# A change to a kernel

A Trainium2 kernel in raw Bass. Each change is traced through the code before it is run; then its result is given, and at the end why.

## The inputs

The reference program's inputs, by name, type and shape:

~~~text
x: float32 [6250, 128]
src: int32 [206250]
dst: int32 [206250]
edge_attr_128: float32 [206250, 128]
edge_attr_128_n2: float32 [206250, 128]
L0_gnn_W_lin: float32 [128, 128]
L0_gnn_W_gcn: float32 [128, 128]
L0_gnn_b_gcn: float32 [128]
L0_gnn_gamma: float32 [128]
L0_gnn_beta: float32 [128]
L1_gnn_Wq: float32 [128, 128]
L1_gnn_bq: float32 [128]
L1_gnn_Wk: float32 [128, 128]
L1_gnn_bk: float32 [128]
L1_gnn_Wv: float32 [128, 128]
L1_gnn_bv: float32 [128]
L1_gnn_Wo: float32 [128, 128]
L1_gnn_bo: float32 [128]
~~~

## The kernel

This version passes the check below. Parts that the changes do not touch are left out, as marked.

~~~python
from contextlib import ExitStack
import concourse.bass as bass
from concourse import mybir
F32 = mybir.dt.float32
I32 = mybir.dt.int32
BF16 = mybir.dt.bfloat16
ALU = mybir.AluOpType
ACT = mybir.ActivationFunctionType
AX_X = mybir.AxisListType.X
P = 128
D = 128
N = 6250
E = 206250
HEADS = 4
DH = D // HEADS
SCALE = float(DH) ** -0.5
EPS = 1e-5
TILES = -(-N // P)
NT = TILES + TILES % 2
SN = P // HEADS
PARTS = P // SN
STILES = -(-N // SN)
W = E // P
TAIL = E - W * P
USED = W + 1
COLS = 1616
SC = 8
GC = 4
GE = GC * P
RING = 4
SGC = 3
SGE = SGC * P
SRING = 6
# ... lines 34 to 37 left out
NGD = groups(TILES, GE, RING)
# ... lines 39 to 41 left out
PAD_KEY = P * P - 1
BIG = 2.0 ** 100
FLOOR = -1.0e29
SORTED_AT = E + GE
JUNK = (COLS - W) * P
NEXT_OUT_OF_ORDER = 63
LOADS_W = 13
HC = 16
HOT_STEPS = COLS // HC
# ... lines 51 to 73 stand in the diff
def apart(m, eng, sem, count):
    if not isinstance(count, int) or count > 0:
        eng.wait_ge(sem, count)
        eng.sem_inc(m["held"], 1)
def steps(eng, body, first, last, unroll):
    for u in range(unroll):
        body(first * unroll + u, u, first)
    with eng.Fori(first + 1, last - 1) as r:
        for u in range(unroll):
            body(r * unroll + u, u, r)
    for u in range(unroll):
        body((last - 1) * unroll + u, u, last - 1)
def rounds(eng, body, first, last, unroll):
    if first == 0:
        for u in range(unroll):
            body(u, u, 0)
    with eng.Fori(max(first, 1), last) as r:
        for u in range(unroll):
            body(r * unroll + u, u, r)
def registers(nc, engine, at):
    _, values = nc.values_load_multi_w_load_instructions(
        at[0], engines=[engine], min_val=0, max_val=at[1],
        skip_runtime_bounds_check_because="the program computes them, in range for any inputs")
    return values
def zero(i):
    return isinstance(i, int) and i == 0
# ... lines 100 to 106 left out
def column(ap, shape):
    return ap.rearrange("p (t a) -> p t a", a=1).to_broadcast(shape)
def row_of(ap, shape):
    return ap.rearrange("p (a d) -> p a d", a=1).to_broadcast(shape)
# ... lines 111 to 114 left out
def load(nc, m, sp):
    sp.wait_ge(m["paddings"], 1)
    dst, src = m["keys"]["dst"], m["keys"]["src"]
    for t, k, shift, loaded in ((m["raw"]["src"], src, 0, "src_loaded"), (m["raw"]["dst"], dst, 0, "keys_loaded"), (m["next"], dst, 1, "keys_loaded")):
        sp.dma_start(t[:, 0:W], k[shift:shift + P * W].rearrange("(p j) -> p j", j=W)).then_inc(m[loaded], 16)
        sp.dma_start(t[0:TAIL - shift, W:USED], k[shift + P * W:E].rearrange("(p a) -> p a", a=1)).then_inc(m[loaded], 16)
# ... lines 121 to 126 left out
    for n in ("b_gcn", "gamma", "beta", "bo"):
        sp.dma_start(m["w"][n][:, :], m["arg"][n].rearrange("(a d) -> a d", a=1).to_broadcast([P, D])).then_inc(m["w_loaded"], 16)
def constants(nc, m, pool):
    c = Chain(pool, m["pool_chain"])
    for t in (m["raw"]["dst"], m["next"], m["raw"]["src"]):
        pool.memset(t[:, :], PAD_KEY)
    pool.memset(m["xres"][:, N // P:NT, :], 0.0)
    pool.memset(m["cnt"][:, :], 0.0).then_inc(m["paddings"], 1)
# ... lines 135 to 150 stand in the diff
    c(pool.memset(m["before_b"][:, :], 1.0))
    pool.affine_select(out=m["before_b"][:, :], in_=m["before_b"][:, :], compare_op=ALU.is_gt, fill=0.0, base=0,
                       pattern=[[1, P]], channel_multiplier=-1)
    c(pool.memset(m["headmask"][:, :], 1.0))
# ... lines 155 to 157 left out
    pool.affine_select(out=m["ident"][:, :], in_=m["ident"][:, :], compare_op=ALU.not_equal, fill=1.0, base=0,
                       pattern=[[-1, P]], channel_multiplier=1)
    pool.affine_select(out=m["before"][:, :], in_=m["before"][:, :], compare_op=ALU.is_gt, fill=0.0, base=0,
                       pattern=[[1, P]], channel_multiplier=-1)
    c(pool.affine_select(out=m["out_b"][:, :], in_=m["out_b"][:, :], compare_op=ALU.not_equal, fill=-BIG, base=0,
                         pattern=[[-1, P]], channel_multiplier=1))
    c(pool.affine_select(out=m["headmask"][:, :], in_=m["headmask"][:, :], compare_op=ALU.is_ge, fill=0.0, base=0,
                         pattern=[[-DH, HEADS]], channel_multiplier=1))
    pool.affine_select(out=m["headmask"][:, :], in_=m["headmask"][:, :], compare_op=ALU.is_ge, fill=0.0, base=DH - 1,
                       pattern=[[DH, HEADS]], channel_multiplier=-1).then_inc(m["consts"], 1)
def normalise(nc, m, dve, c, src, centred, squares, turn):
    shape = [P, NT, D]
# ... lines 170 to 174 left out
    dve.tensor_scalar(m["var"][:, :], m["stat"][:, :], 1.0 / D, EPS, ALU.mult, ALU.add).then_inc(m["sqrt_asked"], 1)
# ... lines 176 to 181 left out
def tile_groups(dve, c, totals, gc, ng, ngi, first, end):
# ... lines 183 to 186 left out
    c(dve.tensor_scalar(ng, ng, float(-(-2 ** 13 // gc)), None, ALU.mult))
    c(dve.tensor_copy(ngi, ng))
    c(dve.tensor_scalar(ngi, ngi, 13, None, ALU.arith_shift_right))
    c(dve.tensor_copy(ng, ngi))
# ... lines 191 to 253 stand in the diff
        half = slice(k * HALF_TILES, (k + 1) * HALF_TILES)
        for values, to in ((end, 0), (step, 1)):
            c(dve.scalar_tensor_tensor(out=m["tot_s"][:, :], in0=values[:, half], scalar=1.0, in1=m["ident"][:, 0:HALF_TILES], op0=ALU.mult, op1=ALU.mult,
                                       accum_out=m["of_tile_s"][:, k, to:to + 1]))
        c(dve.tensor_scalar(m["steps_s"][:, k, :], m["ones"][:, :], m["of_tile_s"][:, k, 1:2], None, ALU.mult))
    c(dve.tensor_scalar(m["past_s"][:, 0, :], m["iota_s"][:, :], m["of_tile_s"][:, 0, 0:1], None, ALU.is_ge))
    dve.tensor_scalar(m["past_s"][:, 1, :], m["iota_s"][:, :], m["of_tile_s"][:, 1, 0:1], m["before"][:, HALF_TILES - 1:HALF_TILES], ALU.is_ge,
                      ALU.mult).then_inc(m["steps_s_ready"], 1)
# ... lines 262 to 264 left out
    for h in range(2):
        at = slice(h * HALF_NGS, (h + 1) * HALF_NGS)
# ... lines 267 to 270 left out
def first_block(nc, m):
    with nc.Block() as block:
        @block.sync
        def _(sp):
            load(nc, m, sp)
            sp.wait_ge(m["pairs_ready"], 1)
            sp.dma_start(in_partitions(m["table_d"][0:P * W, :]), m["pairs"][:, 0:W, :]).then_inc(m["pairs_stored"], 16)
            sp.dma_start(m["table_d"][P * W:E, :], m["pairs"][0:TAIL, W, :]).then_inc(m["pairs_stored"], 16)
            sp.dma_start(in_partitions(m["table_d"][E:E + GE, :]), m["empty"][:, 0:GE // P, :]).then_inc(m["pairs_stored"], 16)
            for j in range(SGC):
                sp.dma_start(in_partitions(m["table_s"][E + j * P:E + j * P + P, :]), m["pad_rows"][:, :, :]).then_inc(m["pairs_stored"], 16)
# ... lines 282 to 284 left out
            sp.wait_ge(m["pairs_stored"], 16 * (3 + SGC))
# ... lines 286 to 289 left out
        def _(dve):
# ... lines 291 to 296 left out
            dve.tensor_copy(m["pairs"][:, :, 1:2], m["raw"]["dst"][:, :].rearrange(one, a=1))
            dve.tensor_scalar(m["pairs"][:, :, 0:1], m["raw"]["src"][:, :].rearrange(one, a=1), float(NT * P - 1), None, ALU.min).then_inc(m["pairs_ready"], 1)
            c(dve.tensor_tensor(m["cum"][:, 0, :], m["next"][:, :], m["raw"]["dst"][:, :], ALU.is_lt))
            c(dve.tensor_reduce(m["cnt"][:, NEXT_OUT_OF_ORDER:NEXT_OUT_OF_ORDER + 1], m["cum"][:, 0, :], AX_X, ALU.add))
            whole, place = m["cum"][:, 0, :].bitcast(I32), m["cum"][:, 1, :]
            c(dve.tensor_scalar(whole, m["raw"]["dst"][:, :], P.bit_length() - 1, None, ALU.arith_shift_right))
            c(dve.tensor_copy(m["square"][:, :], whole))
            c(dve.tensor_scalar(whole, m["raw"]["dst"][:, :], P - 1, None, ALU.bitwise_and))
# ... lines 305 to 314 left out
            def one_hots(i, k):
                need(dve, m["deg_summed"], i - 1)
                for hot, keys, iota, n in ((m["hot_p"], place, m["iota_n"], P), (m["hot_t"], m["square"], m["iota_t"], NT)):
                    last = dve.tensor_tensor(hot[:, k, :, :], column(keys[:, bass.ds(i * HC, HC)], [P, HC, n]),
# ... lines 319 to 335 left out
            tile_groups(dve, c, m["bank"][1][:, 0:n], GC, ng, m["ngi"][:, 0:n], first, end)
# ... lines 337 to 344 left out
            c(dve.tensor_scalar(unsorted, m["bank"][1][:, NEXT_OUT_OF_ORDER:NEXT_OUT_OF_ORDER + 1], 1.0, None, ALU.min))
# ... lines 346 to 353 left out
            c(dve.tensor_scalar(m["steps"][:, :], m["ones"][:, :], m["of_tile"][:, 1:2], None, ALU.mult))
# ... lines 355 to 391 left out
        def _(pe):
# ... lines 393 to 404 left out
            def degrees(i, k):
                pe.wait_ge(m["deg_hot"], i + 1)
                for j in range(HC):
                    last = pe.matmul(m["bank"][7][:, 0:NT], m["hot_p"][:, k, j, :], m["hot_t"][:, k, j, :], start=zero(i) and j == 0, stop=True,
                                     skip_group_check=True)
                last.then_inc(m["deg_summed"], 1)
            def features(i, u, r):
                pe.wait_ge(m["h_ready"], i + 1)
                need(pe, m["hT_ready"], i - 1)
                pe.transpose(m["bank"][2 + u][:, 0:P], m["hs"][:, u, :], m["ident"][:, :]).then_inc(m["h_transposed"], 1)
# ... lines 415 to 423 left out
            pe.matmul(m["bank"][1][:, 0:64], m["ones"][:, :], m["cnt"][:, :], start=True, stop=True).then_inc(m["sums_d"], 1)
            pe.wait_ge(m["past_ready"], 1)
            pe.matmul(m["bank"][2][:, 0:NGD], m["steps"][:, :], m["past"][:, 0:NGD], start=True, stop=True)
            pe.matmul(m["bank"][3][:, 0:NGD], m["ones"][:, :], m["past"][:, 0:NGD], start=True, stop=True).then_inc(m["past_summed"], 1)
            pe.wait_ge(m["steps_s_ready"], 1)
            for h in range(2):
                at = slice(h * HALF_NGS, (h + 1) * HALF_NGS)
                for k in range(2):
                    pe.matmul(m["bank"][4 + h][:, 0:HALF_NGS], m["ones"][0:HALF_TILES, :], m["past_s"][0:HALF_TILES, k, at], start=(k == 0), stop=(k == 1))
                for k in range(2):
                    last = pe.matmul(m["bank"][6 - 6 * h][:, 0:HALF_NGS], m["steps_s"][0:HALF_TILES, k, :], m["past_s"][0:HALF_TILES, k, at],
# ... lines 435 to 548 stand in the diff
        for j in range(SC):
            pool.indirect_dma_start(out=table, out_offset=bass.IndirectOffsetOnAxis(ap=m["row_st"][:, u, j:j + 1], axis=0),
                                    in_=m["pair_st"][:, u, j, :], in_offset=None).then_inc(scattered[u], 16)
    rounds(pool, body, 0, COLS // SC // 2, 2)
    for u in range(2):
        pool.wait_ge(scattered[u], COLS // 2 * 16)
def stage(nc, m, sp, staged, scattered):
    def body(i, u, r):
        apart(m, sp, scattered[u], r * (16 * SC))
        sp.dma_start(m["row_st"][:, u, :], m["row"][:, bass.ds(i * SC, SC)]).then_inc(staged[u], 16)
        sp.dma_start(m["pair_st"][:, u, :, :], m["pairs"][:, bass.ds(i * SC, SC), :]).then_inc(staged[u], 16)
# ... lines 560 to 562 left out
def unsorted_block(nc, m):
    with nc.Block() as block:
        @block.sync
        def _(sp):
# ... lines 567 to 575 left out
        def _(pool):
            with pool.If(out_of_order(m, pool) > 0):
                pool.iota(m["row"][:, :].bitcast(F32), [[P, COLS]], base=SORTED_AT + NGD * GE + 1 - W * P, channel_multiplier=1,
                          allow_small_or_imprecise_dtypes=True).then_inc(m["junk_d"], 1)
# ... lines 580 to 587 left out
                    dve.tensor_scalar(mask, m["square"][:, :], m["iota_t"][:, bass.ds(b, 1)], 0.0, ALU.is_equal, ALU.add,
                                      accum_out=m["cnt"][:, bass.ds(b, 1)]).then_inc(m["part_counted"], 1)
# ... lines 590 to 593 left out
                c(dve.scalar_tensor_tensor(out=pos, in0=m["square"][:, :], scalar=float(TILES), in1=m["row"][:, :].bitcast(F32),
                                           op0=ALU.is_ge, op1=ALU.mult))
                with dve.Fori(0, TILES) as b:
                    dve.tensor_scalar(mask, m["square"][:, :], m["iota_t"][:, bass.ds(b, 1)], None, ALU.is_equal).then_inc(m["placed_d"], 1)
# ... lines 598 to 604 left out
                dve.tensor_scalar(m["row"][:, :], pos, -1.0, None, ALU.add).then_inc(m["rows_d"], 1)
# ... lines 606 to 611 left out
    at, = registers(nc, mybir.EngineType.SP, (m["at_d"][0:1, bass.ds(i, 1)], SORTED_AT + (NGD - 1) * GE))
    return in_partitions(m["table_d"][bass.ds(at, GE), :])
def one_hot(dve, out, iota, keys, first_node, shape, compare=ALU.is_equal):
# ... lines 615 to 618 left out
        pool.indirect_dma_start(out=rows[:, u, j, :], out_offset=None, in_=source,
                                in_offset=bass.IndirectOffsetOnAxis(ap=m["tab"][:, u, j, 0:1], axis=0)).then_inc(gathered[u], 16)
# ... lines 621 to 624 left out
            def body(i, u, r):
                slots = layer0_slots(nc, m, i)
                apart(m, sp, m["l0_hot"], i - (RING - 1))
                apart(m, sp, m["l0_gathered"][u], r * (16 * GC))
                sp.dma_start(m["tab"][:, u, :, :], slots).then_inc(m["l0_tab"][u], 16)
# ... lines 630 to 632 left out
            def body(i, u, r):
                need(pool, m["l0_summed"], i - (RING - 1))
                apart(m, pool, m["l0_tab"][u], r * 16 + 16)
                gather(m, pool, m["g_rows"], m["g_dram"], u, m["l0_gathered"])
# ... lines 637 to 652 left out
            def add(i, u, t):
                dve.wait_ge(m["l0_summed"], i + 1)
                need(dve, m["l0_added"], i)
                dve.tensor_tensor(m["acc"][:, bass.ds(t, 1), :], m["acc"][:, bass.ds(t, 1), :],
                                  row_of(m["bank"][u][:, 0:D], [P, 1, D]), ALU.add).then_inc(m["l0_added"], 1)
            def hot(i, u, r):
                dve.wait_ge(m["l0_tab"][u], r * 16 + 16)
                need(dve, m["l0_summed"], i - (RING - 1))
                one_hot(dve, m["hot"][:, u, :, :], row_of(m["iota_n"][:, :], [P, 1, P]), m["tab"][:, u, :, 1:2],
                        m["node_d"][:, bass.ds(i, 1)], [P, GC, P]).then_inc(m["l0_hot"], 1)
# ... lines 663 to 744 left out
    trK, scores, trE, sums = m["bank"][0:2], m["bank"][2:4], m["bank"][4:6], m["bank"][6:8]
# ... lines 746 to 759 left out
            def body(i, u, r):
                at, = registers(nc, mybir.EngineType.SP, (m["at_si"][0:1, bass.ds(i, 1)], E))
                t, = group_tiles(mybir.EngineType.SP, i, 1)
                apart(m, sp, m["l1_summed"], i - (SRING - 1))
                sp.dma_start(m["kv_rows"][:, u, :, :], in_partitions(m["table_s"][bass.ds(at, SGE), :])).then_inc(m["l1_loaded"][u], 16)
                apart(m, sp, m["max_ready"], i - (SRING - 1))
                sp.dma_start(m["G"][:, u, :], m["G_dram"][bass.ds(t * P, P), :]).then_inc(m["G_loaded"][u], 16)
# ... lines 767 to 781 left out
            def keys(i, u, r):
                pe.wait_ge(m["l1_loaded"][u], r * 16 + 16)
                need(pe, m["kT_ready"], i - 1)
                for j in range(SGC):
                    last = pe.transpose(trK[u % 2][:, j * P:(j + 1) * P], m["kv_rows"][:, u, j, 0:D], m["ident"][:, :])
                last.then_inc(m["k_transposed"], 1)
# ... lines 788 to 802 left out
                def body(i, u, r):
                    score(i, u, r)
                    if not (isinstance(i, int) and i == end - 1):
                        keys(i + 1, ring(u + 1), r if u < SRING - 1 else r + 1)
                    if not before(i, 1, first):
                        weights(i - 1, ring(u - 1))
                    if not before(i, 2, first):
                        add_up(i - 2, ring(u - 2))
# ... lines 811 to 818 left out
            def keys(i, u):
                act.wait_ge(m["k_transposed"], i + 1)
                need(act, m["scored"], i - 1)
                nc.scalar.copy(m["kT"][:, u % 2, :], trK[u % 2][:, 0:SGE]).then_inc(m["kT_ready"], 1)
# ... lines 823 to 834 left out
                def body(i, u, r):
                    if not (isinstance(i, int) and i == end - 1):
                        keys(i + 1, ring(u + 1))
                    if not before(i, 1, first):
                        weights(i - 1, ring(u - 1))
                    exponentials(i, u)
# ... lines 841 to 847 left out
            def hot(i, u, r):
                dve.wait_ge(m["l1_loaded"][u], r * 16 + 16)
                need(dve, m["scored"], i - (SRING - 1))
                one_hot(dve, m["others"][:, u, :, :], row_of(m["iota_h"][:, :], [P, 1, P]), m["kv_rows"][:, u, :, KEY_AT:KEY_AT + 1],
                        m["node_s"][:, bass.ds(i, 1)], [P, SGC, P], ALU.not_equal).then_inc(m["l1_hot"], 1)
# ... lines 853 to 869 left out
            def add(i, u, t):
                dve.wait_ge(m["decay_ready"], i + 1)
                need(dve, m["l1_added"], i)
                dve.wait_ge(m["l1_summed"], i + 1)
                agg = m["agg"][:, bass.ds(t, 1), :]
                dve.scalar_tensor_tensor(out=agg, in0=agg, scalar=m["decay"][:, u:u + 1], in1=row_of(sums[u % 2][:, 0:VW], [P, 1, VW]),
                                         op0=ALU.mult, op1=ALU.add).then_inc(m["l1_added"], 1)
            def part(first, last):
                end = last * SRING
                def body(i, u, r):
                    if u == 0 and before(i, 2, first):
                        tiles.update(enumerate(group_tiles(mybir.EngineType.DVE, i, SRING)))
                    elif u == 0:
                        tiles.update(enumerate(group_tiles(mybir.EngineType.DVE, i - 2, SRING + 2), -2))
                    maxima(i, u, r, tiles[u])
                    if not (isinstance(i, int) and i >= end - 2):
                        hot(i + 2, ring(u + 2), r if u < SRING - 2 else r + 1)
                    if not before(i, 2, first):
                        add(i - 2, ring(u - 2), tiles[u - 2])
# ... lines 889 to 896 left out
def output_block(nc, m):
# ... lines 898 to 904 left out
    with nc.Block() as block:
# ... lines 906 to 916 left out
            def add(i, u):
                dve.wait_ge(m["o_summed"], i + 1)
                xr = m["xres"][:, bass.ds(i, 1), :]
                dve.tensor_tensor(xr, xr, row_of(outs[u][:, 0:D], [P, 1, D]), ALU.add).then_inc(m["o_added"], 1)
# ... lines 921 to 924 left out
        def _(act):
            def copies(i, u):
# ... lines 927 to 931 left out
                nc.scalar.copy(m["has"][:, u, :], trH[u][0:1, 0:P]).then_inc(m["aT_ready"], 1)
            tiles_of_nodes(act, copies)
        @block.tensor
        def _(pe):
            def body(i, u):
                pe.wait_ge(m["y_ready"], i + 1)
                need(pe, m["aT_ready"], i - 1)
                for q in range(PARTS):
                    pe.transpose(trA[u][:, q * P:(q + 1) * P], m["y"][:, u, q, 0:D], m["ident"][:, :])
                    last = pe.matmul(trH[u][0:1, q * SN:(q + 1) * SN], m["y"][:, u, q, D:VW], m["ident"][:, 0:SN], start=True, stop=True)
                last.then_inc(m["a_transposed"], 1)
                if not zero(i):
                    outputs(i - 1, 1 - u)
# ... lines 945 to 953 left out
        def _(sp):
            sp.wait_ge(m["o_added"], TILES)
# ... lines 956 to 958 left out
SEMAPHORES = """
    held paddings consts src_loaded keys_loaded x_loaded w_loaded emptied_d pool_chain dve_chain unsorted_chain
    sqrt_asked sqrt_done pairs_ready pairs_stored counted_d sums_d w_transposed wT_ready w12_summed w12_ready
# ... lines 962 to 968 stand in the diff
    wo_masked wvo_summed wvo_ready rows_ready l1_hot k_transposed kT_ready scored reduced maxing dropped shifted max_ready
    decay_ready exp_ready e_transposed eT_ready l1_summed l1_added y_ready a_transposed aT_ready o_summed o_added out_stored
""".split()
# ... lines 972 to 974 left out
def gnn_kernel(nc, x, src, dst, kv, W_lin, W_gcn, b_gcn, gamma, beta, Wq, bq, Wk, bk, Wv, bv, Wo, bo, out):
# ... lines 976 to 979 left out
    m["table_s"] = nc.dram_tensor("table_s", (E + SGE, ROW), F32).ap()
    m["g_dram"] = nc.dram_tensor("g_dram", (NT * P, D), F32).ap()
    m["G_dram"] = nc.dram_tensor("G_dram", (NT * PARTS * P, P + 1), F32).ap()
    with ExitStack() as whole:
        def place(stack, name, shape, dt=F32):
            return stack.enter_context(nc.sbuf_tensor(name, shape, dt))
        for name in SEMAPHORES:
# ... lines 987 to 993 stand in the diff
                ("wkT", [P, D], F32), ("xres", [P, NT, D], F32), ("mx", [P, STILES], F32), ("hT", [P, 2, P], F32),
                ("tab", [P, RING, GC, 2], I32),
                ("at_si", [P, NGS], I32), ("tile_si", [P, NGS], I32), ("node_s", [P, NGS], F32)):
            m[name] = place(whole, name, shape, dt)
        m["w"] = {n: place(whole, f"w_{n}", [P, D if n not in ("bq", "bk", "bv") else 1]) for n in m["arg"]}
        with ExitStack() as front:
            small = ("stat", "mean", "var", "std", "rstd", "deg", "dinv")
# ... lines 1001 to 1011 stand in the diff
                    ("end", [P, 64], F32), ("adj", [P, 64], F32), ("step", [P, 64], F32), ("tot", [P, 64], F32),
                    ("ngi", [P, STILES], I32), ("first_s", [P, STILES], F32),
                    ("end_s", [P, STILES], F32), ("past", [P, NGD], F32),
                    ("at_f", [P, NGD], F32), ("at_d", [P, NGD], I32), ("tile_d", [P, NGD], F32), ("tile_di", [P, NGD], I32),
# ... lines 1016 to 1031 stand in the diff
                m["next"] = m["cum"][:, 1, :].bitcast(I32)
                m["empty"] = m["g_rows"][:, :, :, :].rearrange("p u c d -> p (u c d)")[:, 0:2 * EMPTY].bitcast(I32).rearrange("p (j w) -> p j w", w=2)
                m["hot"] = m["work"][:, 0:RING * GC, :].rearrange("p (u c) n -> p u c n", u=RING)
                m["past_s"] = m["scratch"][:, 2 * COLS:2 * COLS + 2 * NGS].rearrange("p (k i) -> p k i", k=2)
                m["at_sf"] = m["scratch"][:, 2 * COLS + 2 * NGS:2 * COLS + 3 * NGS]
# ... lines 1037 to 1044 stand in the diff
                layer0_block(nc, m)
            for name, shape, dt in (("qm", [P, 2, PARTS, HEADS, SN], F32), ("gst", [P, 2, PARTS, P + 1], F32)):
                m[name] = place(front, name, shape, dt)
            nodes_block(nc, m)
# ... lines 1049 to 1078 left out
~~~

## The check

Each version is built for the chip and then run in the instruction-level simulator with its race detector on. The run must end, and the outputs must be finite and agree with the reference within bounds. A version can fail by a data race, a semaphore race, a deadlock, NaN or inf, wrong values, a read of memory that it has not written, or a refusal by the build. The simulator fills memory that was never written with NaN and refuses most reads of bytes that still belong to an earlier tile.

## Change 1, to the kernel above

~~~diff
--- before.py
+++ after.py
@@ -51,23 +51,25 @@
 ROW = 272
 ONE_AT = 2 * D
 KEY_AT = 2 * D + 1
-BC = 4
+STREAMS = 8
 KRING = 3
-BODIES = (W - W % BC) // (2 * BC)
-HALF = BODIES * BC
-BODY = 2 * BC
-ORDERED = 4
+STEPS = -(-USED // STREAMS)
+SHORT = STREAMS - (USED - (STEPS - 1) * STREAMS)
+LANES = STILES * STREAMS
+RANK_BANKS = 4
+LANES_BANK = LANES // RANK_BANKS
 HIS, LOS = 13, 16
 LO_BITS = LOS.bit_length() - 1
 SN_BITS = SN.bit_length() - 1
 HG = 6
-HSTEP = HALF // 2
 HM, HN = HG * HIS, HG * LOS
 HALF_TILES = STILES // 2
 HALF_NGS = NGS // 2
 assert USED <= COLS and COLS % (2 * SC) == 0 and COLS % HC == 0 and HOT_STEPS == 2 * NT + 1 and PAD_KEY // P >= TILES
-assert STILES == PARTS * TILES and BODIES % KRING == 0 and USED == 2 * HALF + BC and HSTEP % HG == 0
+assert STILES == PARTS * TILES and LANES % RANK_BANKS == 0 and LANES_BANK <= 512 and STREAMS % 2 == 0 and HN * STREAMS <= 1024
 assert HIS * LOS >= STILES and HM <= P and HALF_TILES * 2 == STILES and HALF_NGS * 2 == NGS and HALF_NGS <= 512
+def stream(s):
+    return s * (STEPS - 1) + max(s - SHORT, 0), STEPS - (s < SHORT)
 def need(eng, sem, count):
     if not isinstance(count, int) or count > 0:
         eng.wait_ge(sem, count)
@@ -135,16 +137,16 @@
     pool.memset(m["ones"][:, :], 1.0)
     pool.memset(m["empty"][:, :, 0:1], 0)
     pool.memset(m["empty"][:, :, 1:2], PAD_KEY)
-    for t in ("iota_d", "iota_s", "iota_n", "iota_t", "iota_b"):
+    for t in ("iota_d", "iota_s", "iota_n", "iota_t"):
         pool.iota(m[t][:, :], [[1, m[t].shape[1]]], base=0, channel_multiplier=0, allow_small_or_imprecise_dtypes=True)
     pool.iota(m["iota_h"][:, :], [[0, HEADS], [1, SN]], base=0, channel_multiplier=0, allow_small_or_imprecise_dtypes=True)
     c(pool.memset(m["pad_rows"][:, :, :], 0.0))
     pool.memset(m["pad_rows"][:, :, KEY_AT:KEY_AT + 1], float(PAD_KEY))
-    c(pool.memset(m["same"][:, :], 1.0))
-    c(pool.affine_select(out=m["same"][:, :], in_=m["same"][:, :], compare_op=ALU.is_ge, fill=0.0, base=0,
-                         pattern=[[-HIS, HG]], channel_multiplier=1))
-    pool.affine_select(out=m["same"][:, :], in_=m["same"][:, :], compare_op=ALU.is_ge, fill=0.0, base=HIS - 1,
-                       pattern=[[HIS, HG]], channel_multiplier=-1)
+    c(pool.memset(m["same"][:, :, :], 1.0))
+    c(pool.affine_select(out=m["same"][:, :, :], in_=m["same"][:, :, :], compare_op=ALU.is_ge, fill=0.0, base=0,
+                         pattern=[[0, STREAMS // 2], [-HIS, HG]], channel_multiplier=1))
+    pool.affine_select(out=m["same"][:, :, :], in_=m["same"][:, :, :], compare_op=ALU.is_ge, fill=0.0, base=HIS - 1,
+                       pattern=[[0, STREAMS // 2], [HIS, HG]], channel_multiplier=-1)
     c(pool.memset(m["not_before"][:, :], 1.0))
     pool.affine_select(out=m["not_before"][:, :], in_=m["not_before"][:, :], compare_op=ALU.is_ge, fill=0.0, base=0,
                        pattern=[[-1, P]], channel_multiplier=1)
@@ -191,63 +193,72 @@
     c(dve.memset(first, 0.0))
     c(dve.tensor_tensor_scan(end, ng, first, 0.0, ALU.add, ALU.add))
     c(dve.tensor_tensor(first, end, ng, ALU.subtract))
-def counted_columns(q):
-    return (q * HSTEP, HSTEP, q // 2, q % 2 == 0) if q < 4 else (2 * HALF, HG, 1, False)
 def source_counts(nc, m, dve, c):
-    whole, f = m["cum"][:, 0, :].bitcast(I32), m["cum"][:, 1, :]
+    whole, tiles = m["cum"][:, 0, :].bitcast(I32), m["cum"][:, 1, :]
     c(dve.tensor_scalar(whole, m["raw"]["src"][:, :], SN_BITS + LO_BITS, None, ALU.arith_shift_right))
     c(dve.tensor_copy(m["square"][:, :], whole))
     c(dve.tensor_scalar(whole, m["raw"]["src"][:, :], SN_BITS, None, ALU.arith_shift_right))
-    c(dve.tensor_copy(m["tile_of"][:, :], whole))
+    c(dve.tensor_copy(tiles, whole))
     c(dve.tensor_scalar(whole, whole, LOS - 1, None, ALU.bitwise_and))
     c(dve.tensor_copy(m["mask"][:, :], whole))
+    c(dve.memset(m["keys_t"][:, STEPS - 1, :], float(PAD_KEY)))
+    for first, end in ((0, SHORT), (SHORT, STREAMS)):
+        at, n = stream(first)
+        dve.tensor_copy(m["keys_t"][:, 0:n, first:end], tiles[:, at:at + (end - first) * n].rearrange("p (s i) -> p i s", i=n))
     c(dve.tensor_reduce(m["delta"][:, :], m["ident"][0:HM, 0:HM].rearrange("p (c h) -> p h c", h=HIS), AX_X, ALU.add))
-    for q in range(5):
-        first, n, half, _ = counted_columns(q)
+    for q in range(STREAMS):
+        first, n = stream(q)
         k = q % 2
         need(dve, m["src_hot_read"], q - 1)
         dve.tensor_tensor(m["hot_hi"][k][:, 0:n, :], column(m["square"][:, first:first + n], [P, n, HIS]),
                           row_of(m["iota_n"][:, 0:HIS], [P, n, HIS]), ALU.is_equal)
         dve.tensor_tensor(m["hot_lo"][k][:, 0:n, :], column(m["mask"][:, first:first + n], [P, n, LOS]),
                           row_of(m["iota_n"][:, 0:LOS], [P, n, LOS]), ALU.is_equal).then_inc(m["src_hot"], 1)
-    dve.wait_ge(m["src_hot_read"], 5)
+    half = STREAMS // 2
     for h in range(2):
-        c(dve.tensor_tensor(m["own"][:, :, :], m["bank"][2 + h][0:HM, 0:HN].rearrange("p (c l) -> p c l", l=LOS),
-                            column(m["same"][0:HM, :], [HM, HG, LOS]), ALU.mult))
-        c(dve.tensor_reduce(m["own_lo"][:, :], m["own"][:, :, :].rearrange("p c l -> p l c"), AX_X, ALU.add))
-        dve.tensor_tensor(m["spread"][:, h, :, :], row_of(m["own_lo"][:, :], [HM, HIS, LOS]), column(m["delta"][:, :], [HM, HIS, LOS]),
-                          ALU.mult).then_inc(m["spread_ready"], 1)
-        dve.wait_ge(m["spread_ready"], h + 1)
+        dve.wait_ge(m["src_hot_read"], half * (h + 1))
+        c(dve.tensor_tensor(m["own"][:, h, :, :, :].rearrange("p s c l -> p (s c) l"),
+                            m["bank"][2 + h][0:HM, 0:half * HN].rearrange("p (x l) -> p x l", l=LOS),
+                            column(m["same"][0:HM, :, :].rearrange("p s c -> p (s c)"), [HM, half * HG, LOS]), ALU.mult))
+    c(dve.tensor_reduce(m["own_lo"][:, :, :], m["own"][:, :, :, :, :].rearrange("p h s c l -> p (h s) l c"), AX_X, ALU.add))
+    shape = [HM, STREAMS, HIS, LOS]
+    dve.tensor_tensor(m["spread"][:, :, :, :], m["own_lo"][:, :, :].rearrange("p s (a l) -> p s a l", a=1).to_broadcast(shape),
+                      m["delta"][:, :].rearrange("p (a h b) -> p a h b", a=1, b=1).to_broadcast(shape), ALU.mult).then_inc(m["spread_ready"], 1)
     dve.wait_ge(m["src_counted"], 1)
-    n = STILES
-    half, total, start = m["cnt_s"][:, 0, :], m["cnt_s"][:, 1, :], m["row_base"][:, 0, :]
-    c(dve.tensor_copy(half, m["bank"][4][:, 0:n]))
-    c(dve.tensor_tensor(total, half, m["bank"][5][:, 0:n], ALU.add))
+    n, base, total = STILES, m["row_base"], m["cnt_s"][:, :]
+    def counts(q):
+        return m["bank"][4 + q // 2][:, q % 2 * HIS * LOS:q % 2 * HIS * LOS + n]
+    c(dve.memset(base[:, 0, :], 0.0))
+    for q in range(STREAMS):
+        c(dve.tensor_tensor(base[:, q + 1, :] if q < STREAMS - 1 else total, base[:, q, :], counts(q), ALU.add))
     c(dve.memset(m["end_s"][:, :], 0.0))
-    c(dve.tensor_tensor_scan(start, total, m["end_s"][:, :], 0.0, ALU.add, ALU.add))
-    c(dve.tensor_tensor(start, start, total, ALU.subtract))
-    dve.tensor_tensor(m["row_base"][:, 1, :], start, half, ALU.add).then_inc(m["row_base_ready"], 1)
+    c(dve.tensor_tensor_scan(m["start_s"][:, :], total, m["end_s"][:, :], 0.0, ALU.add, ALU.add))
+    c(dve.tensor_tensor(m["start_s"][:, :], m["start_s"][:, :], total, ALU.subtract))
+    dve.tensor_tensor(base[:, :, :], base[:, :, :], row_of(m["start_s"][:, :], [P, STREAMS, n]), ALU.add).then_inc(m["row_base_ready"], 1)
 def count_sources(nc, m, pe):
-    for q in range(5):
-        _, n, half, fresh = counted_columns(q)
-        k = q % 2
+    half = STREAMS // 2
+    for q in range(STREAMS):
+        _, n = stream(q)
+        k, at = q % 2, q % half * HN
         pe.wait_ge(m["src_hot"], q + 1)
         for g in range(0, n, HG):
-            last = pe.matmul(m["bank"][2 + half][0:HM, 0:HN], m["hot_hi"][k][:, g:g + HG, :].rearrange("p c h -> p (c h)"),
-                             m["hot_lo"][k][:, g:g + HG, :].rearrange("p c l -> p (c l)"), start=(fresh and g == 0), stop=True, skip_group_check=True)
+            j = min(HG, n - g)
+            last = pe.matmul(m["bank"][2 + q // half][0:j * HIS, at:at + j * LOS], m["hot_hi"][k][:, g:g + j, :].rearrange("p c h -> p (c h)"),
+                             m["hot_lo"][k][:, g:g + j, :].rearrange("p c l -> p (c l)"), start=(q % half == 0 and g == 0), stop=True, skip_group_check=True)
         last.then_inc(m["src_hot_read"], 1)
-    pe.wait_ge(m["spread_ready"], 2)
-    for h in range(2):
-        last = pe.matmul(m["bank"][4 + h][:, 0:HIS * LOS], m["ones"][0:HM, :], m["spread"][:, h, :, :].rearrange("p h l -> p (h l)"),
+    pe.wait_ge(m["spread_ready"], 1)
+    for q in range(0, STREAMS, 2):
+        last = pe.matmul(m["bank"][4 + q // 2][:, 0:2 * HIS * LOS], m["ones"][0:HM, :], m["spread"][:, q:q + 2, :, :].rearrange("p s h l -> p (s h l)"),
                          start=True, stop=True)
     last.then_inc(m["src_counted"], 1)
+    pe.wait_ge(m["row_base_ready"], 1)
 def group_lists(nc, m, dve, c):
     n = STILES
     first, end, adj, step = m["first_s"][:, :], m["end_s"][:, :], m["adj_s"][:, :], m["step_s"][:, :]
     dve.wait_ge(m["row_base_ready"], 1)
-    tile_groups(dve, c, m["cnt_s"][:, 1, :], SGC, step, m["ngi"][:, 0:n], first, end)
+    tile_groups(dve, c, m["cnt_s"][:, :], SGC, step, m["ngi"][:, 0:n], first, end)
     c(dve.tensor_copy(m["used_i"][:, :], m["end_s"][:, n - 1:n]))
-    c(dve.scalar_tensor_tensor(out=adj, in0=first, scalar=-float(SGE), in1=m["row_base"][:, 0, :], op0=ALU.mult, op1=ALU.add))
+    c(dve.scalar_tensor_tensor(out=adj, in0=first, scalar=-float(SGE), in1=m["start_s"][:, :], op0=ALU.mult, op1=ALU.add))
     c(dve.memset(step, 0.0))
     c(dve.tensor_tensor(step[:, 0:n - 1], adj[:, 1:n], adj[:, 0:n - 1], ALU.subtract))
     for k in range(2):
@@ -435,114 +446,99 @@
                                      start=(k == 0), stop=(k == 1))
             last.then_inc(m["lists_summed"], 1)
 def sort_block(nc, m):
-    def load(nc, m, sp, i, u):
-        for s in range(2):
-            rows = m["kv"][0:P * W, :].rearrange("(p j) w -> p j w", j=W)[:, bass.ds(i * BC + s * HALF, BC), :]
-            sp.dma_start(m["ring"][:, u, s * BC:(s + 1) * BC, 0:2 * D], rows).then_inc(m["rows_loaded"][u], 16)
-    def last_of(i):
-        return isinstance(i, int) and i == BODIES - 1
+    def columns(i):
+        return STREAMS if i < STEPS - 1 else STREAMS - SHORT
+    def slots(i):
+        return range(STREAMS - columns(i), STREAMS)
+    sent_before = [sum(16 * columns(j) for j in range(i % KRING, i, KRING)) for i in range(STEPS + KRING)]
+    loads = [1 + (i < STEPS - 1) if i < STEPS - 1 else 2 for i in range(STEPS)]
+    loaded_by = [sum(16 * loads[j] for j in range(i % KRING, i + 1, KRING)) for i in range(STEPS)]
     with nc.Block() as block:
         @block.sync
         def _(sp):
-            def body(i, u, r):
-                apart(m, sp, m["rows_sent"][u], r * (16 * BODY))
-                load(nc, m, sp, i, u)
-            rounds(sp, body, 0, BODIES // KRING, KRING)
-            apart(m, sp, m["rows_sent"][0], BODIES // KRING * (16 * BODY))
-            rows = m["kv"][0:P * W, :].rearrange("(p j) w -> p j w", j=W)[:, 2 * HALF:W, :]
-            sp.dma_start(m["ring"][:, 0, BC:2 * BC - 1, 0:2 * D], rows).then_inc(m["rows_loaded"][0], 16)
-            sp.dma_start(m["ring"][0:TAIL, 0, 2 * BC - 1, 0:2 * D], m["kv"][P * W:E, :]).then_inc(m["rows_loaded"][0], 16)
+            rows = m["kv"][0:P * W, :].rearrange("(p j) w -> p j w", j=W)
+            for i in range(STEPS):
+                u = i % KRING
+                need(sp, m["rows_sent"][u], sent_before[i])
+                if i < STEPS - 1:
+                    for first, end in ((0, SHORT), (SHORT, STREAMS)):
+                        at, n = stream(first)
+                        here = rows[:, at:min(at + (end - first) * n, W), :]
+                        if first == 0:
+                            sp.dma_start(m["ring"][:, u, first:end, 0:2 * D], here.rearrange("p (s i) w -> p s i w", i=n)[:, :, i, :]).then_inc(m["rows_loaded"][u], 16)
+                        else:
+                            sp.dma_start(m["ring"][:, u, first:end, 0:2 * D], rows[:, at + i:at + i + (end - first - 1) * n + 1:n, :]).then_inc(m["rows_loaded"][u], 16)
+                else:
+                    at, n = stream(SHORT)
+                    sp.dma_start(m["ring"][:, u, SHORT:STREAMS - 1, 0:2 * D], rows[:, at + i:at + i + (STREAMS - SHORT - 2) * n + 1:n, :]).then_inc(m["rows_loaded"][u], 16)
+                    sp.dma_start(m["ring"][0:TAIL, u, STREAMS - 1, 0:2 * D], m["kv"][P * W:E, :]).then_inc(m["rows_loaded"][u], 16)
         @block.scalar
         def _(act):
-            def keys(u, first, s):
-                return nc.scalar.copy(m["ring"][:, u, s * BC:(s + 1) * BC, KEY_AT:KEY_AT + 1],
-                                      m["raw"]["src"][:, bass.ds(first, BC)].rearrange("p (c a) -> p c a", a=1))
             act.wait_ge(m["ones_ready"], 1)
-            def body(i, u, r):
-                apart(m, act, m["rows_sent"][u], r * (16 * BODY))
-                keys(u, i * BC, 0)
-                keys(u, i * BC + HALF, 1).then_inc(m["keys_ready"], 1)
-            rounds(act, body, 0, BODIES // KRING, KRING)
-            apart(m, act, m["rows_sent"][0], BODIES // KRING * (16 * BODY))
-            keys(0, 2 * HALF, 1).then_inc(m["keys_ready"], 1)
+            for i in range(STEPS):
+                u = i % KRING
+                need(act, m["rows_sent"][u], sent_before[i])
+                for first, end in ((0, SHORT), (SHORT, STREAMS)):
+                    at, n = stream(first)
+                    if i < n:
+                        last = nc.scalar.copy(m["ring"][:, u, first:end, KEY_AT:KEY_AT + 1],
+                                              m["raw"]["src"][:, at:at + (end - first) * n].rearrange("p (s i) -> p s i", i=n)[:, :, i:i + 1])
+                last.then_inc(m["keys_ready"], 1)
         @block.gpsimd
         def _(pool):
+            pool.iota(m["ruler"][:, :].rearrange("p (t s) -> p t s", s=STREAMS), [[1, STILES], [0, STREAMS]], base=0, channel_multiplier=0,
+                      allow_small_or_imprecise_dtypes=True).then_inc(m["ruler_ready"], 1)
             pool.memset(m["ring"][:, :, :, ONE_AT:], 1.0).then_inc(m["ones_ready"], 1)
             pool.wait_ge(m["ones_ready"], 1)
-            def send(u, k, n):
-                pool.indirect_dma_start(out=m["table_s"], out_offset=bass.IndirectOffsetOnAxis(ap=m["place"][0:n, u, k:k + 1], axis=0),
-                                        in_=m["ring"][0:n, u, k, :], in_offset=None).then_inc(m["rows_sent"][u], 16)
-            def body(i, u, r):
+            for i in range(STEPS):
+                u = i % KRING
                 pool.wait_ge(m["places_ready"], i + 1)
                 pool.wait_ge(m["keys_ready"], i + 1)
-                apart(m, pool, m["rows_loaded"][u], r * 32 + 32)
-                for k in range(BODY):
-                    send(u, k, P)
-            rounds(pool, body, 0, BODIES // KRING, KRING)
-            pool.wait_ge(m["places_ready"], BODIES + 1)
-            pool.wait_ge(m["keys_ready"], BODIES + 1)
-            apart(m, pool, m["rows_loaded"][0], BODIES // KRING * 32 + 32)
-            for k in range(BC, BODY):
-                send(0, k, P if k < BODY - 1 else TAIL)
-            for u in range(KRING):
-                pool.wait_ge(m["rows_sent"][u], BODIES // KRING * (16 * BODY) + (16 * BC if u == 0 else 0))
+                pool.wait_ge(m["rows_loaded"][u], loaded_by[i])
+                for k in slots(i):
+                    n = TAIL if i == STEPS - 1 and k == STREAMS - 1 else P
+                    pool.indirect_dma_start(out=m["table_s"], out_offset=bass.IndirectOffsetOnAxis(ap=m["place"][0:n, u, k:k + 1], axis=0),
+                                            in_=m["ring"][0:n, u, k, :], in_offset=None).then_inc(m["rows_sent"][u], 16)
+            for i in range(STEPS, STEPS + KRING):
+                pool.wait_ge(m["rows_sent"][i % KRING], sent_before[i])
         @block.vector
         def _(dve):
-            def hot(n, k, column):
-                need(dve, m["counted"], n - (ORDERED - 1))
-                dve.tensor_scalar(m["among"][:, k, :], m["iota_b"][:, :], m["tile_of"][:, bass.ds(column, 1)], None,
-                                  ALU.is_equal).then_inc(m["hot_ready"], 1)
-            def select(n, k, bank, u, slot):
-                dve.wait_ge(m["ranked"], n + 1)
-                dve.scalar_tensor_tensor(out=m["picked"][:, k % 2, :], in0=m["bank"][bank][:, 0:STILES], scalar=1.0, in1=m["among"][:, k, :],
-                                         op0=ALU.mult, op1=ALU.mult, accum_out=m["place_f"][:, u, slot:slot + 1]).then_inc(m["selected"], 1)
-            def body(i, u, r):
-                for k in range(BODY):
-                    c, s = k // 2, k % 2
-                    if k < BODY - 2:
-                        hot(i * BODY + k + 2, (k + 2) % ORDERED, i * BC + c + 1 + s * HALF)
-                    elif not last_of(i):
-                        hot(i * BODY + k + 2, (k + 2) % ORDERED, i * BC + BC + s * HALF)
-                    else:
-                        hot(i * BODY + k + 2, (k + 2) % ORDERED, 2 * HALF + s)
-                    select(i * BODY + k, k % ORDERED, s, u, s * BC + c)
-                dve.wait_ge(m["selected"], i * BODY + BODY)
-                apart(m, dve, m["rows_sent"][u], r * (16 * BODY))
-                dve.tensor_copy(m["place"][:, u, :], m["place_f"][:, u, :]).then_inc(m["places_ready"], 1)
-            for s in range(2):
-                hot(s, s, s * HALF)
-            steps(dve, body, 0, BODIES // KRING, KRING)
-            for t in range(BC):
-                n = BODIES * BODY + t
-                if t >= 2:
-                    hot(n, n % ORDERED, 2 * HALF + t)
-                select(n, n % ORDERED, 1, 0, BC + t)
-            dve.wait_ge(m["selected"], BODIES * BODY + BC)
-            apart(m, dve, m["rows_sent"][0], BODIES // KRING * (16 * BODY))
-            dve.tensor_copy(m["place"][:, 0, BC:BODY], m["place_f"][:, 0, BC:BODY]).then_inc(m["places_ready"], 1)
+            def hot(i):
+                need(dve, m["counted"], i - 1)
+                dve.tensor_tensor(m["among"][:, i % 2, :].rearrange("p (t s) -> p t s", s=STREAMS),
+                                  m["ruler"][:, :].rearrange("p (t s) -> p t s", s=STREAMS),
+                                  row_of(m["keys_t"][:, i, :], [P, STILES, STREAMS]), ALU.is_equal).then_inc(m["hot_ready"], 1)
+            dve.wait_ge(m["ruler_ready"], 1)
+            hot(0)
+            for i in range(STEPS):
+                if i < STEPS - 1:
+                    hot(i + 1)
+                dve.wait_ge(m["ranked"], i + 1)
+                dve.tensor_tensor(m["products"][:, :].rearrange("p (b x) -> p b x", b=RANK_BANKS), m["banks"][:, 0:RANK_BANKS, 0:LANES_BANK],
+                                  m["among"][:, i % 2, :].rearrange("p (b x) -> p b x", b=RANK_BANKS), ALU.mult).then_inc(m["selected"], 1)
+                need(dve, m["rows_sent"][i % KRING], sent_before[i])
+                dve.wait_ge(m["selected"], i + 1)
+                with nc.allow_low_precision(reason="sums of one whole number below 2 ** 18 and zeros"):
+                    dve.tensor_reduce(m["place"][:, i % KRING, :], m["products"][:, :].rearrange("p (t s) -> p s t", s=STREAMS), AX_X,
+                                      ALU.add).then_inc(m["places_ready"], 1)
         @block.tensor
         def _(pe):
-            for s in range(2):
-                pe.matmul(m["bank"][s][:, 0:STILES], m["ident"][:, :], m["row_base"][:, s, :], start=True, stop=True)
-            def rank(n, k, s):
-                pe.wait_ge(m["hot_ready"], n + 1)
-                pe.matmul(m["bank"][s][:, 0:STILES], m["before_b"][:, :], m["among"][:, k, :], start=False, stop=True,
-                          skip_group_check=True).then_inc(m["ranked"], 1)
-            def count(n, k, s):
-                pe.wait_ge(m["selected"], n + 1)
-                pe.matmul(m["bank"][s][:, 0:STILES], m["not_before"][:, :], m["among"][:, k, :], start=False, stop=True,
-                          skip_group_check=True).then_inc(m["counted"], 1)
-            def body(i, u, r):
-                for k in range(BODY):
-                    rank(i * BODY + k, k % ORDERED, k % 2)
-                    if k > 0 or not zero(i):
-                        count(i * BODY + k - 1, (k - 1) % ORDERED, (k - 1) % 2)
-            rounds(pe, body, 0, BODIES // KRING, KRING)
-            count(BODIES * BODY - 1, (BODIES * BODY - 1) % ORDERED, 1)
-            for t in range(BC):
-                n = BODIES * BODY + t
-                rank(n, n % ORDERED, 1)
-                count(n, n % ORDERED, 1)
+            base = m["row_base"][:, :, :].rearrange("p s t -> p t s")
+            tiles = LANES_BANK // STREAMS
+            for b in range(RANK_BANKS):
+                pe.matmul(m["banks"][:, b, 0:LANES_BANK], m["ident"][:, :], base[:, b * tiles:(b + 1) * tiles, :], start=True, stop=True)
+            def add(i, b, weights):
+                return pe.matmul(m["banks"][:, b, 0:LANES_BANK], weights[:, :], m["among"][:, i % 2, b * LANES_BANK:(b + 1) * LANES_BANK],
+                                 start=False, stop=True, skip_group_check=True)
+            for i in range(STEPS):
+                pe.wait_ge(m["hot_ready"], i + 1)
+                for b in range(RANK_BANKS):
+                    last = add(i, b, m["before_b"])
+                last.then_inc(m["ranked"], 1)
+                pe.wait_ge(m["selected"], i + 1)
+                for b in range(RANK_BANKS):
+                    last = add(i, b, m["not_before"])
+                last.then_inc(m["counted"], 1)
 def scatter(nc, m, pool, table, staged, scattered):
     def body(i, u, r):
         apart(m, pool, staged[u], r * 32 + 32)
@@ -962,7 +958,7 @@
     h_ready h_transposed hT_ready hw_summed hw_read junk_d placed_d rows_d
     deg_hot deg_summed deg_ready deg_root g_ready g_stored norm_ready
     src_hot src_hot_read spread_ready src_counted row_base_ready steps_s_ready lists_summed
-    hot_ready ranked selected counted places_ready keys_ready ones_ready
+    hot_ready ranked selected counted places_ready keys_ready ones_ready ruler_ready
     past_ready past_summed part_counted part_summed
     l0_hot l0_summed l0_added
     h2_ready h2_transposed h2T_ready q_summed q_ready G_summed G_copied G_ready
@@ -987,7 +983,8 @@
             m[name] = whole.enter_context(nc.semaphore(name))
         for name, n in SEMAPHORE_RINGS.items():
             m[name] = [whole.enter_context(nc.semaphore(f"{name}{i}")) for i in range(n)]
-        m["bank"] = [whole.enter_context(nc.psum_tensor(f"bank{i}", [P, 512], F32)) for i in range(8)]
+        m["banks"] = whole.enter_context(nc.psum_tensor("bank", [P, 8, 512], F32))
+        m["bank"] = [m["banks"][:, i, :] for i in range(8)]
         for name, shape, dt in (
                 ("ident", [P, P], F32), ("ones", [P, P], F32), ("iota_n", [P, P], F32), ("iota_h", [P, P], F32), ("headmask", [P, HEADS], F32),
                 ("out_b", [P, P], BF16), ("wvo", [P, HEADS * D], F32), ("bvo", [1, D], F32), ("used_i", [P, 1], I32),
@@ -1001,11 +998,12 @@
             for name, shape, dt in (
                     *((n, [P, NT], F32) for n in small), ("flags", [P, 4], F32), ("flags_i", [P, 1], I32),
                     ("qscale", [P, HEADS], F32), ("qbias", [P, HEADS], F32), ("of_tile", [P, 2], F32), ("steps", [P, P], F32),
-                    ("iota_b", [P, STILES], F32), ("before_b", [P, P], BF16), ("not_before", [P, P], BF16), ("same", [P, HG], F32),
-                    ("delta", [HM, HIS], F32), ("own", [HM, HG, LOS], F32), ("own_lo", [HM, LOS], F32), ("spread", [HM, 2, HIS, LOS], F32),
-                    ("cnt_s", [P, 2, STILES], F32), ("row_base", [P, 2, STILES], F32), ("adj_s", [P, STILES], F32), ("step_s", [P, STILES], F32),
+                    ("before_b", [P, P], BF16), ("not_before", [P, P], BF16), ("same", [P, STREAMS // 2, HG], F32),
+                    ("delta", [HM, HIS], F32), ("own_lo", [HM, STREAMS, LOS], F32),
+                    ("cnt_s", [P, STILES], F32), ("start_s", [P, STILES], F32), ("row_base", [P, STREAMS, STILES], F32), ("keys_t", [P, STEPS, STREAMS], BF16),
+                    ("adj_s", [P, STILES], F32), ("step_s", [P, STILES], F32),
                     ("tot_s", [P, HALF_TILES], F32), ("of_tile_s", [P, 2, 2], F32), ("steps_s", [P, 2, P], F32),
-                    ("place_f", [P, KRING, BODY], F32), ("place", [P, KRING, BODY], I32),
+                    ("place", [P, KRING, STREAMS], I32),
                     ("before", [P, P], F32), ("wvT", [P, D], F32), ("wo_heads", [P, HEADS, D], F32), ("w_linT", [P, D], F32), ("w12", [P, D], F32), ("hs", [P, 2, D], F32),
                     ("iota_d", [P, NGD], F32), ("iota_s", [P, NGS], F32), ("iota_t", [P, NT], F32),
                     ("cnt", [P, 64], F32), ("ng", [P, 64], F32), ("first_d", [P, 64], F32), ("base_d", [P, 64], F32),
@@ -1016,16 +1014,15 @@
                     ("node_d", [P, NGD], F32),
                     ("row_st", [P, 2, SC], I32), ("pair_st", [P, 2, SC, 2], I32),
                     ("work", [P, NT, D], F32), ("acc", [P, NT, D], F32),
-                    ("tile_of", [P, COLS], F32), ("pairs", [P, COLS, 2], I32)):
+                    ("pairs", [P, COLS, 2], I32)):
                 m[name] = place(front, name, shape, dt)
             with ExitStack() as sorting:
                 for name, shape, dt in (
-                        ("square", [P, COLS], F32), ("scratch", [P, max(KRING * BODY * ROW, 4 * COLS)], F32), ("pad_rows", [P, 1, ROW], F32),
-                        ("among", [P, ORDERED, STILES], BF16), ("picked", [P, 2, STILES], BF16),
+                        ("square", [P, COLS], F32), ("scratch", [P, max(KRING * STREAMS * ROW, 4 * COLS)], F32), ("pad_rows", [P, 1, ROW], F32),
                         ("g_rows", [P, RING, GC, D], F32)):
                     m[name] = place(sorting, name, shape, dt)
                 m["raw"] = {k: place(sorting, f"raw_{k}", [P, COLS], I32) for k in ("dst", "src")}
-                m["ring"] = m["scratch"][:, 0:KRING * BODY * ROW].rearrange("p (u c w) -> p u c w", u=KRING, c=BODY)
+                m["ring"] = m["scratch"][:, 0:KRING * STREAMS * ROW].rearrange("p (u c w) -> p u c w", u=KRING, c=STREAMS)
                 m["mask"] = m["scratch"][:, 0:COLS]
                 m["row"] = m["scratch"][:, COLS:2 * COLS].bitcast(I32)
                 m["cum"] = m["scratch"][:, 2 * COLS:4 * COLS].rearrange("p (k j) -> p k j", k=2)
@@ -1037,8 +1034,14 @@
                 m["hot_p"] = m["scratch"][:, 0:HC * P].bitcast(BF16).rearrange("p (k c n) -> p k c n", k=2, c=HC)
                 m["hot_t"] = m["scratch"][:, HC * P:HC * (P + NT)].bitcast(BF16).rearrange("p (k c n) -> p k c n", k=2, c=HC)
                 hots = [m[n][:, :, :].rearrange("p t d -> p (t d)") for n in ("work", "acc")]
-                m["hot_hi"] = [t[:, 0:HSTEP * HIS // 2].bitcast(BF16).rearrange("p (c h) -> p c h", h=HIS) for t in hots]
-                m["hot_lo"] = [t[:, HSTEP * HIS // 2:HSTEP * (HIS + LOS) // 2].bitcast(BF16).rearrange("p (c l) -> p c l", l=LOS) for t in hots]
+                m["hot_hi"] = [t[:, 0:STEPS * HIS // 2].bitcast(BF16).rearrange("p (c h) -> p c h", h=HIS) for t in hots]
+                m["hot_lo"] = [t[:, STEPS * HIS // 2:STEPS * (HIS + LOS) // 2].bitcast(BF16).rearrange("p (c l) -> p c l", l=LOS) for t in hots]
+                wide = STREAMS * HIS * LOS
+                m["own"] = hots[0][0:HM, 3200:3200 + STREAMS * HN].rearrange("p (h s c l) -> p h s c l", h=2, s=STREAMS // 2, c=HG)
+                m["spread"] = hots[1][0:HM, 3200:3200 + wide].rearrange("p (s h l) -> p s h l", s=STREAMS, h=HIS)
+                m["among"] = hots[0][:, 0:LANES].bitcast(BF16).rearrange("p (k x) -> p k x", k=2)
+                m["ruler"] = hots[0][:, LANES:LANES + LANES // 2].bitcast(BF16)
+                m["products"] = m["row_base"][:, :, :].rearrange("p s t -> p (s t)")
                 first_block(nc, m)
                 sort_block(nc, m)
                 unsorted_block(nc, m)
~~~

### Trace

1. Hunks in order.
   - Constants: BC, BODIES, HALF and ORDERED go; STREAMS, STEPS, SHORT, LANES, LANES_BANK and `stream` arrive.
   - `constants`: `iota_b` goes, `same` becomes [P, 4, 6].
   - `source_counts`/`count_sources`: eight streams, `keys_t`, `own`, `own_lo`, `spread`, `row_base`, `start_s`, `cnt_s`, banks 2 to 7, and a new PE wait on `row_base_ready`.
   - `group_lists`: reads `cnt_s` and `start_s`.
   - `sort_block`: unrolled to 202 steps, with `ruler`, `among`, `products`, `place`, banks 0 to 3.
   - Allocations: one PSUM tensor `banks`; `own`, `spread`, `among` and `ruler` move into `work`/`acc`; `products` aliases `row_base`.

2. Constants. W = 1611, TAIL = 42, USED = 1612, STEPS = 202, SHORT = 8 - (1612 - 1608) = 4. STILES = 196, LANES = 1568, LANES_BANK = 392. The asserts hold: 392 <= 512, and 96 * 8 = 768 <= 1024. `stream(0)` = (0, 201), `stream(3)` = (603, 201), `stream(4)` = (804, 202), `stream(7)` = (1410, 202). The last ends at 1612, so the streams cover every used column once.

3. `keys_t`. The chained memset fills row 201 with the pad. The first copy writes rows 0..200, lanes 0..3, from columns 0..803. The second writes rows 0..201, lanes 4..7, from 804..1611. Does a pad key match a tile? 16383 in BF16 is 16384, and padded rows of column 1611 give 511, which rounds to 512. Neither equals a number up to 195. The reads come in the next block.

4. Source counting on PE. A stream of 201 columns has 33 groups of six and one of three; 202 leaves four. Each group writes `[0:j*13, at:at+j*16]`, at = 0, 96, 192, 288. `start` is true only at q = 0 and q = 4. Does q = 1 then add to stale data? The Trainium skill (PSUM) says that `first_mm` clears the bits of the whole 2 KiB bank over the written quadrants. 78 partitions cover quadrants 0 to 2, so the first full group of q = 1 overwrites. The short groups then add on bits already set. The counts are sound.

5. Hot buffers. k alternates, and `need(dve, m["src_hot_read"], q - 1)` makes q = 2 wait for the read of q = 0. Each buffer takes 202*29/2 = 2929 words, and `own` and `spread` start at 3200 and end at 3968 and 4864. The passing code used words 0..5828 of both tensors here, so the extent in this block shrinks. DVE reads bank 2 after 4 and bank 3 after 8, while PE may still be in bank 3 at the first. Those are different banks.

6. Shapes. `own` is [78, 2, 4, 6, 16]; the reduce sees (h s)=8, l=16, c=6. `spread` is [78, 8, 13, 16], with three free dimensions in each operand. The mask `13c' <= p <= 13c'+12` matches partitions laid out as (c h). The four count matmuls take 416 columns each, into banks 4 to 7, and `counts(q)` reads 196 at 0 or 208. Only one input comes from PSUM. `base[:, q+1]` is the running sum, q = 7 gives the total, and adding `start_s` finishes it.

7. Do banks 6 and 7 still hold something? Bank 7 holds degrees. The `mask` written at the start of `source_counts` overlaps `hot_p`, so degree matmuls are over by then; the lines that read bank 7 out are left out. Bank 6 is written by the lists only after `steps_s_ready`, which DVE raises after its reads of the counts. The added PE wait on `row_base_ready` depends on nothing but `src_counted`, which PE has raised, so it cannot hang.

8. `products` over `row_base`. PE reads `base` in its four start matmuls, then ranks and increments `ranked`. DVE writes `products` only after `ranked` >= 1. The Trainium skill (TensorE) states that matmuls start and complete in program order, so that wait covers the `base` reads. `group_lists` now reads `start_s`, not `row_base`.

9. Rank loop. Lane is t*8+s, and bank b holds tiles 49b..49b+48, the same in `base`, `among` and `products`. Trip 0: hot(0), hot(1), PE adds `before_b` and raises `ranked` to 1, DVE multiplies and raises `selected` to 1, and PE adds `not_before` and raises `counted` to 1. Trip 1: hot(2) waits for `counted` >= 1 before it rewrites slot 0. Trip 200: hot(201) waits for 200. Trip 201 makes no hot. PE writes banks 0 to 3 only outside the DVE read, by `ranked` and `selected`, so there is no collision. The reduce waits on `selected` for `products`; the next multiply rewrites it on the same in-order engine.

10. Places. The reduce sums one whole number below 2**18 and zeros, exact in fp32, into I32, under `allow_low_precision`. Slot reuse: sent_before[3] = 128, sent_before[201] = 67*128 = 8576, and sent_before[204] = 8640, which includes the last four sends. Entries 202 and 203 cover slots 1 and 2. Each wait names everything outstanding on its slot, so another DMA cannot meet it.

11. Loads. Lanes 0..3 take `rows[:, 0:804]` at i. Lanes 4..7 take 804+i with step 202, and at i = 200 the last is 1610 < 1611. At i = 201 the three columns are 1005, 1207, 1409 into slots 4..6, and 42 tail rows go to slot 7. Every step has two loads, matching `loads`. The scalar engine skips streams 0..3 at i = 201, and Pool sends slots 4..7, the last with n = 42. The key column is written after `ones_ready`; it and the one columns are disjoint from 0:2D.

12. `ruler` takes words 1568..2351 of `work` and `among` 0..1567. Pool writes `ruler` and DVE waits on `ruler_ready`. Is `work` live across the sort? The layer-0 block uses its words 0 to 2047 as `hot`, so nothing in those is kept beyond that start. Whether a store out of `work` from the first block is waited before its end stands in omitted lines. No printed line shows such a store.

13. Space. Removed are `tile_of` 6464 bytes, `among` and `picked` 2352, `spread` 1664, `iota_b` 784 and smaller ones. Added are `row_base` 4704, `keys_t` 3232 and about 500. The total falls. `banks` is 16 KiB, eight banks as before, and each view stays within one bank for matmuls.

14. No fault follows from the printed lines. The riskiest new access is `among` and `ruler` in `work` during the sort, then `products` over `row_base`. The second is closed by the wait on `ranked`; the first by `hot` taking most of the same words later and the block boundary. The forecast is a pass, with some doubt left to the omitted users of `work` and bank 7.

Verdict before the run: it passes the check (chance of passing: 77 in 100).

### Result

The version failed with a data race.

~~~text
RaceCondition: Single-core race (core 0)
WRITE(scratch) without proper synchronization with prior op WRITE(scratch) that updates keys_loaded to 48, but this WRITE only waited on keys_loaded >= 0. The prior op is SDMA packets on HWDGE queue of SP (qSPDynamicHW) engines 0,1,2,3,4,5,6,7,8,9,10,11,12,13,14,15 (#4 on engine 0).
Prior Instruction I-57 :  SP DMACopy out=[dt.int32@scratch_set+4848:[[6528, 128], [1, 1611]]] in=[dt.int32@in_dst_set+1:[[1611, 128], [1, 1611]]] queue=qSPDynamicHW mode=Copy oob_is_err=True cce_op=AluOpType.bypass single_packet=False ant_dge_precooked=True  update:S[keys_loaded]+=16
Current Instruction I-143 : DVE TensorCopy wait:S[dve_chain]>=3 out=[dt.float32@scratch_set+4848:[[6528, 128], [1, 1616]]] in=[dt.int32@scratch_set+3232:[[6528, 128], [1, 1616]]]  update:S[dve_chain]++1
~~~

## Trying a fix

The DVE copy I-143 writes `scratch` at byte 4848 of... the printed offset 4848, which is word 3 * COLS: `cum[:, 1, :]`, the new home of `tiles`. The same words are `m["next"]`, and the SP load I-57 into them raises `keys_loaded` to 48. The copy waits only for `dve_chain` >= 3, the three chained operations before `c(dve.tensor_copy(tiles, whole))`, so `source_counts` likely runs on `src_loaded` alone. The change moved the copy there from `tile_of`. A wait on all 64 of `keys_loaded` would not do: the later `is_lt` still needs `next`, which the copy would have destroyed. This repair supplies other words. `row`, at COLS to 2 * COLS of `scratch`, is filled later, in the unsorted block, and lies clear of `mask`, `cum` and the loads.

~~~diff
--- before.py
+++ after.py
@@ -195,5 +195,5 @@
     c(dve.tensor_tensor(first, end, ng, ALU.subtract))
 def source_counts(nc, m, dve, c):
-    whole, tiles = m["cum"][:, 0, :].bitcast(I32), m["cum"][:, 1, :]
+    whole, tiles = m["cum"][:, 0, :].bitcast(I32), m["scratch"][:, COLS:2 * COLS]
     c(dve.tensor_scalar(whole, m["raw"]["src"][:, :], SN_BITS + LO_BITS, None, ALU.arith_shift_right))
     c(dve.tensor_copy(m["square"][:, :], whole))
~~~

The copy no longer meets the loads of `next`, and `next` survives for the order test. No space is added. The later `hot_p` and `hot_t` overlap the new words, but DVE writes them after it has read `tiles` into `keys_t`. Left are omitted users of `row` or banks 6 and 7, and a fault in the sort that the early stop hid; the printed waits there look sound, so a pass is likely. Chance of passing: 80 in 100.

The patched version failed with a data race.

~~~text
RaceCondition: Single-core race (core 0)
WRITE(row_base) without proper synchronization with prior op READ(row_base) which is DVE instruction #338, but this WRITE is only synchronized with DVE instructions through #337.
Prior Instruction I-7765 : DVE TensorReduce wait:S[selected]>=1 out=[dt.int32@place_set:[[24, 128], [1, 8]]] in=[dt.float32@row_base_set:[[1568, 128], [1, 8], [8, 196]]] op=AluOpType.add axis=AxisListType.X  update:S[places_ready]++1
Current Instruction I-7769 : DVE TensorTensor wait:S[ranked]>=2 out=[dt.float32@row_base_set:[[1568, 128], [1, 1568]]] in=[dt.float32@bank_set:[[4096, 128], [512, 4], [1, 392]], dt.bfloat16@work_set+1568:[[12800, 128], [1, 1568]]] op=AluOpType.mult  update:S[selected]++1
~~~

### A second try, on top of the first

The run shows the first cause right and its patch sufficient: the race on `scratch` is gone, and one that it hid now shows, in the sort. I-7765 is the `tensor_reduce` of trip 0, waiting for `selected` >= 1, reading `products` (`row_base`) and raising `places_ready`. I-7769 is the multiply of trip 1, waiting for `ranked` >= 2 and rewriting all 1568 words. `ranked` comes from PE, which waits for `hot_ready` and `selected`, never for the reduce; so the multiply is ordered through DVE instruction #337 but not #338. Step 9 took the in-order engine as enough for this rewrite. The change's single `products` buffer brought it. The multiply of trip i must wait for `places_ready` >= i; a second buffer would only postpone the clash. The slots of `among` are covered by `counted`, those of `place` by `rows_sent`.

~~~diff
--- before.py
+++ after.py
@@ -515,4 +515,5 @@
                     hot(i + 1)
                 dve.wait_ge(m["ranked"], i + 1)
+                need(dve, m["places_ready"], i)
                 dve.tensor_tensor(m["products"][:, :].rearrange("p (b x) -> p b x", b=RANK_BANKS), m["banks"][:, 0:RANK_BANKS, 0:LANES_BANK],
                                   m["among"][:, i % 2, :].rearrange("p (b x) -> p b x", b=RANK_BANKS), ALU.mult).then_inc(m["selected"], 1)
~~~

Each reduce raises `places_ready` by one, so at trip i the count i means that every earlier reduce has finished reading `products`. The wait cannot hang: those reduces stand before it on DVE. The next increment comes after the wait, so no semaphore race arises. No memory is added. What remains is a fault in the later steps, the values or the blocks after the sort; the printed counts there agree, which favours a pass. Chance of passing: 83 in 100.

The patched version passed the check.

The runs bear out both hunks: the first alone let the check reach the sort, and with the second it passed (not run on a chip). Together they remove both races that the check reported. No run on a chip shows that the multiply's write could overtake the reduce's reads on the same engine, where `hot(i + 1)` stands between them on all trips but the last, so the second hunk is known only to satisfy the check.

- "byte 4848" is an element offset.
- "only postpone the clash" is false: `ranked` for trip i follows `hot(i)`, issued after reduce i - 2.
- That `row` is first filled in the unsorted block rests on left-out lines; the passing run met no clash there.

## Why change 1 failed

Data has landed only at the full semaphore count (the Trainium skill, DMA). Before the change `tile_of` kept the two writes apart.

In the check, DVE program order alone does not let a write follow a read; a wait or an explicit drain must. `picked` had two slots, and no printed line read it.

A chip could be harmed by the first fault: if the DMA lands between the write of `tiles` and the copies into `keys_t`, rows get wrong places; if it lands before that write, the order test reads tile numbers (inferred, not run).

The trace in hindsight. Step 3 left out the deciding question. Its values hold, but it followed only `keys_t` and never asked where `tiles` lives: "The first copy writes rows 0..200". The line `m["next"] = m["cum"][:, 1, :].bitcast(I32)` and the three-entry DMA loop in `load` show the owner of those bytes.

Step 7 assumed the opposite order, "degree matmuls are over by then", from the overlap of `mask` with `hot_p`; an overlap fixes no order. The first message puts the source counting early on DVE. Two printed signs pointed there: `src` has its own semaphore, `src_loaded`, and the added `pe.wait_ge(m["row_base_ready"], 1)` keeps later PE work off banks that DVE still reads.

Step 9 closed the rewrite of `products` with "the same in-order engine", and the second message refutes that closure for the check. The code showed the gap: `hot(i + 1)` is issued before the reduce of trip i, so the next `ranked` can be raised without that reduce.

Step 14 named `products` among the riskiest accesses but called it closed by `ranked`, which covers the reads of `base` and not the reduce. It missed `tiles` in `cum`. Its "No fault follows from the printed lines" was false for `products` under this check: the lines that decide it are printed. The counts in steps 2 and 10 recount correctly.

To carry over. When a change replaces a separate tensor by a view of shared scratch, list every other view of those words, check that each access through them is ordered before the new write or after its last read, and check that no reader still needs what the write destroys. When a loop rewrites one buffer whose last reader is a compute instruction, find the counted wait or the explicit drain that covers that reader, directly or, for example, through a later compute instruction of that reader's engine; this check asks for it on the same engine too, as here on DVE.
